# A change to a kernel

A Trainium2 kernel in raw Bass. Each change is traced through the code before it is run; then its result is given, and at the end why.

## The inputs

From the reference program:

~~~python
kernel_name = 'mk_prb_d2_jaxref_r8_3f05f6'
~~~

The reference program's inputs, by name, type and shape:

~~~text
L0_attn_x: float32 [2, 512, 256]
L0_attn_Wq: float32 [128, 256]
L0_attn_Wk: float32 [128, 256]
L0_attn_Wv: float32 [256, 256]
L0_attn_Wo: float32 [256, 256]
L0_ffn_gate_w: float32 [64, 256]
L0_ffn_w1: float32 [64, 176, 256]
L0_ffn_w2: float32 [64, 256, 176]
L0_ffn_w3: float32 [64, 176, 256]
L0_ffn_sw1: float32 [352, 256]
L0_ffn_sw2: float32 [256, 352]
L0_ffn_sw3: float32 [352, 256]
L1_attn_time_maa_k: float32 [1, 1, 256]
L1_attn_time_maa_v: float32 [1, 1, 256]
L1_attn_time_maa_r: float32 [1, 1, 256]
L1_attn_time_maa_g: float32 [1, 1, 256]
L1_attn_time_decay: float32 [32, 1]
L1_attn_time_faaaa: float32 [32, 1]
L1_attn_Wr: float32 [256, 256]
L1_attn_Wk: float32 [256, 256]
L1_attn_Wv: float32 [256, 256]
L1_attn_Wg: float32 [256, 256]
L1_attn_Wo: float32 [256, 256]
L1_attn_gamma: float32 [256]
L1_attn_beta: float32 [256]
L1_ffn_w_fc: float32 [640, 256]
L1_ffn_w_proj: float32 [256, 640]
~~~

## The kernel

This version passes the check below. Parts that the changes do not touch are left out, as marked.

~~~python
import numpy as np
import concourse.bass as bass
from concourse import mybir
from contextlib import ExitStack
F32 = mybir.dt.float32
BF16 = mybir.dt.bfloat16
I32 = mybir.dt.int32
U32 = mybir.dt.uint32
ALU = mybir.AluOpType
ACT = mybir.ActivationFunctionType
AX = mybir.AxisListType.X
P = 128
B, S, D = 2, 512, 256
N = B * S
NT = N // P
TPB = NT // B
DC = D // P
LN_EPS = 1e-5
H0, TOPK, DV = 128, 32, 2
Q4 = P // TOPK
HG = H0 // Q4
PARTS = 3
ROWS = PARTS * PARTS * 2 * Q4
COLS = 1 + 2 * DV
E, INTER, KSEL, CAP = 64, 176, 6, 128
SHARED = 2 * INTER
IC = INTER // 2
SROWS = [128, 128, SHARED - 256]
TAB = D + E
PAD = N + CAP
H1, HN = 32, 8
HH = P // HN
GN_EPS = 1e-5 * 144
FF = 640
FC = FF // P
CONST = {}
# ... lines 37 to 39 left out
NCONST = sum(n for _, n in CONST.values())
# ... lines 41 to 55 left out
def block_kernel(nc, x, consts, w_qk, w_v, w_gate, w_sh13, w_sh2, w_o0, w_13, w_2, maa, td_row, td_col, u_row,
# ... lines 57 to 59 left out
    tok_tab = nc.dram_tensor("tok_tab", (PAD, TAB), F32, kind="Internal").ap()
    val_tab = nc.dram_tensor("val_tab", (N * H0, DV), F32, kind="Internal").ap()
    q_dram = nc.dram_tensor("q_dram", (PARTS, 2 * Q4, B, HG, S), BF16, kind="Internal").ap()
    k_dram = nc.dram_tensor("k_dram", (PARTS, 2, B, H0, TOPK), BF16, kind="Internal").ap()
    routed = [nc.dram_tensor(f"routed{i}", (PAD, D), F32, kind="Internal").ap() for i in range(2)]
    ctx = ExitStack()
    with ctx:
        def sb(name, shape, dt=F32):
            return ctx.enter_context(nc.sbuf_tensor(name, shape, dt))
        def sem(name):
            return ctx.enter_context(nc.semaphore(name))
        xs = sb("xs", [P, NT, D])
        xn = sb("xn", [P, NT, TAB])
# ... lines 73 to 84 left out
        def const(name):
            at, n = CONST[name]
            return cst[:, at:at + n]
        ident = const("ident")
        BIGW = 44000
        big = sb("big", [P, BIGW])
        used = [0]
        def carve(words, rows=P, at=None):
            start = used[0] if at is None else at
            if at is None:
                used[0] += words
            assert start + words <= BIGW, (start, words)
            return big[0:rows, start:start + words]
        def v3(ap, a, n):
            return ap.rearrange("p (a n) -> p a n", a=a)
# ... lines 100 to 129 left out
        sk = carve(B * HG * P // 2, ROWS).bitcast(BF16).rearrange("p (g n) -> p g n", g=B * HG)
        sk_all = carve(B * HG * P // 2, at=sk_at)
        racc = [v3(carve(NT * D, at=sk_at + i * NT * D), NT, D) for i in range(2)]
        ex_at = used[0]
        ex = v3(carve(4 * S), 4, S)
        avT = carve(S)
        sgb = v3(carve(3 * S, at=ex_at), 3, S)
        W13 = DC * 2 * INTER
        ring_at = used[0]
        carve(4 * (W13 + 2 * D))
        w13r = [v3(carve(W13, at=ring_at + r * (W13 + 2 * D)), DC, 2 * INTER) for r in range(4)]
        w2r = [v3(carve(2 * D, IC, at=ring_at + r * (W13 + 2 * D) + W13), 2, D) for r in range(4)]
        q32 = v3(carve(2 * N, at=ring_at), 2, N)
        qrest = v3(carve(2 * N, at=ring_at + 2 * N), 2, N)
        nat_at = used[0]
        carve(NT * D + S + 2 * CAP)
        vnat = v3(carve(NT * D, at=nat_at), NT, D)
        slotk = carve(S, at=nat_at + NT * D)
        slots = carve(CAP, at=nat_at + NT * D + S)
        slotr = carve(CAP, at=nat_at + NT * D + S + CAP)
        qmask = v3(carve(NT * H0), NT, H0)
        hs = v3(carve(3 * N), 3, N)
        sidx = carve(E).bitcast(I32)
        rt8 = v3(carve(NT * 8), NT, 8)
# ... lines 154 to 176 left out
        edrow = carve(H1)
# ... lines 178 to 199 left out
        wmask = carve(H1 * P).rearrange("p (h n) -> p h n", h=H1)
        assert used[0] <= moe_at, (used[0], moe_at)
        PS = [ctx.enter_context(nc.psum_tensor(f"ps{i}", [P, 512], F32)) for i in range(8)]
# ... lines 203 to 225 left out
        s_gate = sem("gates_ready")
# ... lines 227 to 236 left out
        s_qmp = sem("qT_in_psum")
# ... lines 238 to 240 left out
        s_hs = sem("shared_hidden_ready")
        s_tab = sem("token_table_stored")
        s_vtab = sem("value_table_stored")
# ... lines 244 to 248 left out
        s_vg = sem("values_gathered")
# ... lines 250 to 261 left out
        s_sc = [sem(f"routed_added{i}") for i in range(2)]
        s_vpr = sem("values_placed")
        s_lp = sem("attn_logits_in_psum")
# ... lines 265 to 271 left out
        s_racc = sem("routed_loaded")
# ... lines 273 to 281 left out
        s_tsum = sem("thresholds_ready")
# ... lines 283 to 285 left out
        s_wm1 = sem("decay_tables_exp")
# ... lines 287 to 320 left out
        s_o = sem("out_ready")
        s_out = sem("out_stored")
        s_dve = sem("vector_chain")
        NPAIR = 3 * B
        NG = B * 8
        LAST = NG - 1
        oT_at = [(), (0, 1, 2), (3, 4, 5), (6, 7)]
        SLOTS = 4
        UNITS = B * TPB * 2
        block = ctx.enter_context(nc.Block())
        @block.sync
        def _(sp):
            for b in range(B):
# ... lines 334 to 344 left out
            sp.wait_ge(s_fill, 1)
            sp.dma_start(tok_tab[N:PAD, :], zero).then_inc(s_tab, 16)
            sp.wait_ge(s_v, NT)
            sp.dma_start(val_tab.rearrange("(t p h) d -> p t (h d)", p=P, h=H0), vnat).then_inc(s_vtab, 16)
            sp.wait_ge(s_qpart, 2)
            for side in range(2):
                for h4 in range(Q4):
                    for a in range(PARTS):
                        sp.dma_start(q_dram[a, side * Q4 + h4, :, :, :].rearrange("b g n -> g b n"),
                                     qparts[HG * h4:HG * (h4 + 1), side, a, :].rearrange("p (b n) -> p b n", b=B))\
                          .then_inc(s_qst, 16)
            def weights(u, group):
                sp.dma_start(w13r[u].rearrange("p c n -> p (c n)").unsqueeze(1), w13_v[u, :, group, :])\
                  .then_inc(s_wm[u], 16)
                sp.dma_start(w2r[u].rearrange("p c n -> p (c n)").unsqueeze(1), w2_v[u, :, group, :])\
                  .then_inc(s_wm[u], 16)
            w13_v = w_13.rearrange("(g u) p c n -> u p g (c n)", u=SLOTS)
            w2_v = w_2.rearrange("(g u) p c n -> u p g (c n)", u=SLOTS)
            sp.wait_ge(s_qmp, 2)
            for u in range(SLOTS):
                weights(u, slice(0, 1))
            sp.wait_ge(s_gate, 1)
            sp.dma_start(tok_tab[0:N, :].rearrange("(t p) d -> p t d", p=P), xn[:, :, :]).then_inc(s_tab, 16)
            sp.wait_ge(s_dk, 1)
            for b in range(B):
                for side in range(2):
                    n = (2 * b + side) * TOPK
                    sp.dma_start(k_dram[:, side, b, :, :].rearrange("a h j -> h a j"), dkparts[:, :, n:n + TOPK])\
                      .then_inc(s_kst, 16)
            sp.wait_ge(s_kst, 16 * 2 * B)
            sp.wait_ge(s_fill, 2)
            for side in range(2):
                for h4 in range(Q4):
                    for b in range(B):
                        first = side * Q4 + h4
                        sp.dma_start(sk[first:first + 17:8, b * HG:(b + 1) * HG, TOPK * h4:TOPK * (h4 + 1)],
                                     k_dram[:, side, b, HG * h4:HG * (h4 + 1), :]).then_inc(s_skl, 16)
            sp.wait_ge(s_skl, 16 * 2 * Q4 * B)
# ... lines 383 to 387 left out
            def q_rows(group):
                for a in range(PARTS):
                    for ap in range(PARTS):
                        first = (a * PARTS + ap) * 2 * Q4
                        sp.dma_start(qx[first:first + 2 * Q4, :, :].rearrange("r c n -> r (c n)").unsqueeze(1),
                                     q_v[a, :, group, :]).then_inc(s_qxl, 16)
            sp.wait_ge(s_qst, 16 * 2 * PARTS * Q4)
            q_rows(slice(0, 1))
            sp.wait_ge(s_lp, 4)
            q_rows(slice(1, 2))
            def next_weights(g, u, group):
                sp.wait_ge(s_yp, g * SLOTS + (u - SLOTS + 1))
                weights(u, group)
            with sp.Fori(1, E // SLOTS - 1) as g:
                for u in range(SLOTS):
                    next_weights(g, u, bass.ds(g, 1))
                    if u == 1:
                        sp.wait_ge(s_lp, g * 4 + 4)
                        q_rows(bass.ds(g + 1, 1))
            for u in range(SLOTS):
                next_weights(E // SLOTS - 1, u, slice(E // SLOTS - 1, E // SLOTS))
            sp.wait_ge(s_y, E + 1)
            sp.dma_start(w5, w_rkvgo).then_inc(s_w5, 16)
            sp.dma_start(edrow, td_row.partition_broadcast(P)).then_inc(s_l1c, 16)
            sp.dma_start(urow, u_row.partition_broadcast(P)).then_inc(s_l1c, 16)
            sp.dma_start(edcol, td_col).then_inc(s_l1c, 16)
            sp.dma_start(maat, maa).then_inc(s_l1c, 16)
            sp.dma_start(gb[:, 0, :], gamma.partition_broadcast(P)).then_inc(s_gb, 16)
            sp.dma_start(gb[:, 1, :], beta.partition_broadcast(P)).then_inc(s_gb, 16)
            sp.wait_ge(s_lp, NG * 4)
            for i in range(2):
                sp.wait_ge(s_sc[i], 16 * (1 + E // 2))
                sp.dma_start(racc[i], routed[i][0:N, :].rearrange("(t p) d -> p t d", p=P)).then_inc(s_racc, 16)
            for t in range(NT):
                sp.wait_ge(s_o, t + 1)
                sp.dma_start(out_v[:, t, :], xs[:, t, :]).then_inc(s_out, 16)
            sp.wait_ge(s_out, 16 * NT)
        @block.gpsimd
        def _(pool):
# ... lines 427 to 436 left out
            for i in range(2):
                nc.gpsimd.dma_start(routed[i].rearrange("(r p) d -> p r d", p=P),
                                    zero[:, 0:D].rearrange("p (a d) -> p a d", a=1).broadcast_to([P, PAD // P, D]))\
                  .then_inc(s_sc[i], 16)
            def rsqrt(n, half):
                t = slice(half * TPB, (half + 1) * TPB)
                pool.wait_ge(s_var, B * n + half + 1)
                nc.gpsimd.tensor_tensor(rstd[:, 1, t], rstd[:, 0, t], rsm[:, 2, t], ALU.pow).then_inc(s_rstd, 1)
# ... lines 445 to 451 left out
            for side in range(2):
                nc.gpsimd.tensor_tensor(qparts[:, side, 2, :], qrest[:, side, :], qparts[:, side, 1, :], ALU.subtract)\
                  .then_inc(s_qpart, 1)
            def value_gather(n):
                group, rest = divmod(n, 8)
                if n == NV // B:
                    pool.wait_ge(s_vidx, 2)
                side, c = divmod(rest, 4)
                b, g4 = divmod(group, 8)
                col = (2 * b + side) * HG + 4 * g4 + c
                nc.gpsimd.indirect_dma_start(vals[:, group, side, c, :], None, val_tab,
                                             bass.IndirectOffsetOnAxis(ap=vidxT[:, col:col + 1], axis=0))\
                  .then_inc(s_vg if n >= 8 else s_vg0, 16)
            def token_gather(e):
                if e >= SLOTS:
                    pool.wait_ge(s_y, e - SLOTS + 2)
                nc.gpsimd.indirect_dma_start(xe[:, e % SLOTS, :], None, tok_tab,
                                             bass.IndirectOffsetOnAxis(ap=sidx[:, e:e + 1], axis=0))\
                  .then_inc(s_xe[e % SLOTS], 16)
            def routed_add(e):
                pool.wait_ge(s_y, e + 2)
                pool.wait_ge(s_sc[e % 2], 16 * (1 + e // 2))
                nc.gpsimd.indirect_dma_start(routed[e % 2], bass.IndirectOffsetOnAxis(ap=sidx[:, e:e + 1], axis=0),
                                             ye[:, e % 2, :], None, compute_op=ALU.add)\
                  .then_inc(s_sc[e % 2], 16)
            NV = B * 2 * HG
            FIRST = 44
            pool.wait_ge(s_vidx, 1)
            pool.wait_ge(s_vtab, 16)
            done = 0
            while done < FIRST:
                value_gather(done)
                done += 1
            pool.wait_ge(s_sidx, 1)
            pool.wait_ge(s_tab, 32)
            for e in range(3):
                token_gather(e)
            for e in range(E):
                if e + 3 < E:
                    token_gather(e + 3)
                for _ in range(2 if e % 2 else 1):
                    if done < NV:
                        value_gather(done)
                        done += 1
                routed_add(e)
            assert done == NV
            for half in range(B):
                rsqrt(1, half)
            pool.wait_ge(s_wm1, 1)
            nc.gpsimd.affine_select(out=wmask, in_=wmask, compare_op=ALU.is_ge, fill=0.0, base=-1,
                                    pattern=[[0, H1], [1, P]], channel_multiplier=-1).then_inc(s_wmc, 1)
            pool.wait_ge(s_xn, NT + 1)
            nc.gpsimd.memset(kq, 0.0).then_inc(s_wmc, 1)
# ... lines 505 to 514 left out
        def _(act):
            def xnT_copies(base, tiles=range(NT)):
                for t in tiles:
                    act.wait_ge(s_xnTp, base + t + 1)
                    nc.scalar.activation(xnT[:, :, t * P:(t + 1) * P],
                                         PS[t % 2][:, 0:D].rearrange("p (c n) -> p c n", c=DC), ACT.Copy)\
                      .then_inc(s_xnT, 1)
            xnT_copies(0)
            act.wait_ge(s_kp, 1)
            for b in range(B):
                nc.scalar.activation(keys[:, b, 0, :], PS[2 + b][:, ::-1], ACT.Copy)
                nc.scalar.activation(keys[:, b, 1, :], PS[2 + b][:, :], ACT.Copy, scale=-1.0).then_inc(s_keys, 1)
            act.wait_ge(s_qp, 1)
            for b in range(B):
# ... lines 529 to 539 left out
            act.wait_ge(s_lgs, 1)
            nc.scalar.activation(sc[:, :, 0:E], lg, ACT.Exp).then_inc(s_lge, 1)
            for k in range(2):
                act.wait_ge(s_qmp, k + 1)
                nc.scalar.activation(qmask[:, 4 * k:4 * k + 4, :], PS[k][:, :].rearrange("p (t h) -> p t h", t=4),
                                     ACT.Sign).then_inc(s_qm, 1)
# ... lines 546 to 548 left out
            act.wait_ge(s_abs, 1)
            nc.scalar.activation(absd, w_pj1.rearrange("p c n -> p (c n)"), ACT.Abs, accum_out=tsum[:, 1:2])\
              .then_inc(s_abs, 1)
            def shared_tanh(i):
                rows = SROWS[i // B]
                act.wait_ge(s_shp, i + 1)
                if i < 3:
                    nc.scalar.activation(sh1[0:rows, i, :], PS[2 * i][0:rows, :], ACT.Copy)
                    nc.scalar.activation(hs[0:rows, i // B, (i % B) * S:(i % B + 1) * S], PS[2 * i + 1][0:rows, :],
                                         ACT.Copy)
                nc.scalar.activation((sga, sgb)[i // 3][0:rows, i % 3, :], PS[2 * (i % 3)][0:rows, :], ACT.Tanh,
                                     scale=0.5).then_inc(s_sht, 1)
            act.wait_ge(s_skTp, 1)
            nc.scalar.activation(slotk, PS[6][:, :], ACT.Copy).then_inc(s_skT, 1)
# ... lines 563 to 566 left out
            def tokens_in(e, u):
                act.wait_ge(s_xeTp, e + 1)
                nc.scalar.activation(xeT[:, u % 2, :, :], PS[0][:, 0:D].rearrange("p (c n) -> p c n", c=DC),
                                     ACT.Copy).then_inc(s_xeT, 1)
            def tanh(e, u):
                act.wait_ge(s_hp, e + 1)
                nc.scalar.activation(th[:, u % 2, :], PS[1][:, 0:INTER], ACT.Tanh, scale=0.5).then_inc(s_th, 1)
            def scale_out(e, u, free, gate):
                act.wait_ge(s_yp, e + 1)
                act.wait_ge(s_sc[u % 2], free)
                nc.scalar.activation(ye[:, u % 2, :], PS[3][:, 0:D], ACT.Copy, scale=gate).then_inc(s_y, 1)
            def exps(g, u):
                for c in (2 * u, 2 * u + 1):
                    act.wait_ge(s_lp, g * 4 + (c + 1))
                    nc.scalar.activation(ex[:, c, :], PS[4 + c % 2][:, :], ACT.Exp).then_inc(s_ex, 1)
            def place_values(g, group, first=False):
                if first:
                    act.wait_ge(s_vg0, 128)
                else:
                    act.wait_ge(s_vg, (g - 1) * 128 + 128)
                for h4 in range(Q4):
                    r = slice(32 * h4, 32 * h4 + 32)
                    c = COLS * h4 + 1
                    last = nc.scalar.activation(
                        vps[r, :, c:c + 2 * DV].rearrange("p g (s d) -> p s g d", s=2),
                        vals[r, group, :, :, :].rearrange("p k s g d -> p (k s) g d"), ACT.Copy)
                    if first and h4 == 0:
                        last.then_inc(s_y, 1)
                last.then_inc(s_vpr, 1)
            def unit(g, u, gate, group):
                if g is LAST:
                    for t in oT_at[u]:
                        oT_copy(t)
                elif u < 2:
                    exps(g + 1, u)
                if g is not LAST or u + 1 < SLOTS:
                    tanh(g * SLOTS + (u + 1), u + 1)
                if g is not LAST and u == 1:
                    place_values(g + 1, group)
                if g is not LAST or u + 2 < SLOTS:
                    tokens_in(g * SLOTS + (u + 2), u)
                scale_out(g * SLOTS + u, u, g * 32 + 16 * (1 + u // 2), gate)
            def oT_copy(t):
                act.wait_ge(s_oTp, t + 1)
                nc.scalar.activation(oT[:, :, t * P:(t + 1) * P],
                                     PS[6 + t % 2][:, 0:D].rearrange("p (c n) -> p c n", c=DC),
                                     ACT.Copy).then_inc(s_oT, 1)
            act.wait_ge(s_fill, 5)
            gates = xe[:, :, D:TAB].rearrange("p r (g u) -> p r u g", u=SLOTS)
            tokens_in(0, 0)
            tanh(0, 0)
            exps(0, 0)
            exps(0, 1)
            place_values(0, slice(0, 1), first=True)
            tokens_in(1, 1)
            with act.Fori(0, LAST) as g:
                for u in range(SLOTS):
                    unit(g, u, gates[:, u, u, bass.ds(g, 1)], bass.ds(g + 1, 1))
            for u in range(SLOTS):
                unit(LAST, u, gates[:, u, u, LAST:NG], None)
            act.wait_ge(s_l1c, 64)
            nc.scalar.activation(edrow, edrow, ACT.Exp).then_inc(s_ed, 1)
            nc.scalar.activation(edcol, edcol, ACT.Exp).then_inc(s_ed, 1)
            act.wait_ge(s_edn, 1)
            nc.scalar.activation(kdec, edrow, ACT.Exp, scale=const("jdec")).then_inc(s_kdec, 1)
            nc.scalar.activation(wall, edcol, ACT.Exp, scale=float(P))
            for f in range(2):
                nc.scalar.activation(wb[:, f, :], const("steps"), ACT.Exp, scale=edcol[:, f:f + 1])
            for b in range(B):
                xnT_copies(NT, range(b * TPB, (b + 1) * TPB))
                for f in range(FC):
                    i = b * FC + f
                    act.wait_ge(s_ffp, i + 1)
                    nc.scalar.activation(hf[:, f, b * S:(b + 1) * S], PS[2 + i % 6][:, :], ACT.Relu).then_inc(s_relu, 1)
                    if b:
                        for h in range(f * 7, min(f * 7 + 7, H1)):
                            last = nc.scalar.activation(wmask[:, h, :], const("pdist"), ACT.Exp, scale=edrow[:, h:h + 1])
            last.then_inc(s_wm1, 1)
            act.wait_ge(s_wmc, 2)
            for i in range(4):
                f, n = divmod(i, 2)
                act.wait_ge(s_kTp, i + 1)
                for q in range(4):
                    r = slice(32 * q, 32 * q + 32)
# ... lines 651 to 663 left out
            for t in range(NT):
                act.wait_ge(s_gp, t + 1)
                nc.scalar.activation(gn[:, t, :], PS[t % 4][:, 0:D], ACT.Tanh, scale=0.5).then_inc(s_gt, 1)
            for t in range(NT):
                for f in range(2):
# ... lines 669 to 683 left out
        def _(dve):
            steps = [0]
            def note(ins):
                steps[0] += 1
                ins.then_inc(s_dve, 1)
            def settle():
                dve.wait_ge(s_dve, steps[0])
            def link(ins):
                note(ins)
                settle()
            def wide(ap, *shape):
                return ap.broadcast_to([P, *shape])
            def tiles_of(half):
                return range(half * TPB, (half + 1) * TPB)
            def ln_stats(half):
                for t in tiles_of(half):
                    note(nc.vector.bn_stats(stats[:, t, :], xs[:, t, :]))
                settle()
                for t in tiles_of(half):
                    note(nc.vector.bn_aggr(mv[:, t, :], stats[:, t, :]))
                settle()
                tiles = slice(half * TPB, (half + 1) * TPB)
                nc.vector.tensor_scalar(rstd[:, 0, tiles], mv[:, tiles, 1], LN_EPS, None, ALU.add).then_inc(s_var, 1)
            def ln_apply(n, half):
                dve.wait_ge(s_rstd, B * n + half + 1)
                for t in tiles_of(half):
                    nc.vector.tensor_scalar(xn[:, t, 0:D], xs[:, t, :], mv[:, t, 0:1], rstd[:, 1, t:t + 1],
                                            ALU.subtract, ALU.mult).then_inc(s_xn, 1)
# ... lines 712 to 719 left out
            def router_shift():
                dve.wait_ge(s_lgp, 1)
                note(nc.vector.memset(sc[:, :, E:E + 2], -1.0))
                link(nc.vector.tensor_reduce(rsm[:, 0, :], lp, AX, ALU.max))
                nc.vector.tensor_tensor(lg, lp, rsm[:, 0, :].unsqueeze(2).broadcast_to([P, NT, E]), ALU.subtract)\
                  .then_inc(s_lgs, 1)
# ... lines 726 to 751 left out
            def split(src, parts):
                link(nc.vector.tensor_copy(parts[0], src))
                link(nc.vector.tensor_tensor(src, src, parts[0], ALU.subtract))
                link(nc.vector.tensor_copy(parts[1], src))
                return nc.vector.tensor_tensor(parts[2], src, parts[1], ALU.subtract)
# ... lines 757 to 774 left out
            ins.then_inc(s_skey, 1)
            nc.vector.tensor_tensor(xn[:, :, D:TAB], lg, sc[:, :, 0:E], ALU.mult).then_inc(s_gate, 1)
            dve.wait_ge(s_skT, 1)
            for r in range(CAP // 8):
# ... lines 779 to 785 left out
            link(nc.vector.tensor_scalar(nat_tmp[:, 1, :], PS[6][:, 0:E], 0.0, None, ALU.is_equal))
            link(nc.vector.tensor_tensor(nat_tmp[:, 1, :], PS[6][:, P + E:2 * P], nat_tmp[:, 1, :], ALU.mult))
            link(nc.vector.tensor_tensor(key, PS[6][:, 0:E], nat_tmp[:, 1, :], ALU.add))
            link(nc.vector.tensor_scalar(nat_tmp[:, 1, :], key, 0.0, const("slot"), ALU.is_equal, ALU.mult))
            link(nc.vector.tensor_scalar(key, key, -1.0, float(N), ALU.mult, ALU.add))
            nc.vector.tensor_tensor(sidx, key, nat_tmp[:, 1, :], ALU.add).then_inc(s_sidx, 1)
            for i in range(NPAIR):
                rows, k = SROWS[i // B], 2 * (i % 3)
                h = hs[0:rows, i // B, (i % B) * S:(i % B + 1) * S]
                dve.wait_ge(s_sht, i + 1)
                if i < 3:
                    g = sga[0:rows, i, :]
                    link(nc.vector.scalar_tensor_tensor(g, g, 1.0, sh1[0:rows, i, :], ALU.add, ALU.mult))
                    nc.vector.scalar_tensor_tensor(h, g, 0.5, h, ALU.mult, ALU.mult).then_inc(s_hs, 1)
                else:
                    link(nc.vector.scalar_tensor_tensor(h, sgb[0:rows, i - 3, :], 1.0, PS[k][0:rows, :],
                                                        ALU.add, ALU.mult))
                    nc.vector.scalar_tensor_tensor(h, h, 0.5, PS[k + 1][0:rows, :], ALU.mult, ALU.mult)\
                      .then_inc(s_hs, 1)
            dve.wait_ge(s_absp, 1)
            link(nc.vector.tensor_scalar(tsum[:, 2:4], PS[7][:, 0:2], 1.0 / (FF * D), 1e-5, ALU.mult, ALU.max))
            link(nc.vector.tensor_scalar(tsum[:, 4:6], tsum[:, 2:4], 0.7, None, ALU.mult))
            link(nc.vector.tensor_scalar(tsum[:, 6:8], tsum[:, 4:6], -1.0, None, ALU.mult))
            nc.vector.tensor_scalar(tsum[:, 2:4], tsum[:, 2:4], -1.0, None, ALU.mult).then_inc(s_tsum, 1)
            dve.wait_ge(s_tsum, 1)
            def hidden(e, u):
                dve.wait_ge(s_th, e + 1)
                nc.vector.scalar_tensor_tensor(ge[:, u % 2, :], th[:, u % 2, :], 1.0, PS[1][:, 0:INTER],
                                               ALU.add, ALU.mult).then_inc(s_ge, 1)
                dve.wait_ge(s_ge, e + 1)
                nc.vector.scalar_tensor_tensor(hm[:, u % 2, :], ge[:, u % 2, :], 0.5,
                                               PS[1][:, INTER:2 * INTER], ALU.mult, ALU.mult).then_inc(s_hm, 1)
            def hidden_T(e, u):
                dve.wait_ge(s_hTp, e + 1)
                nc.vector.tensor_copy(heT[:, u % 2, :, :], PS[2][0:IC, 0:2 * P].rearrange("p (c n) -> p c n", c=2))\
                  .then_inc(s_hT, 1)
            def out_copy(g):
                dve.wait_ge(s_av, g + 1)
                nc.vector.tensor_copy(avT, PS[6][:, :]).then_inc(s_avT, 1)
            NORM = 9
            def normalise(b, g, k):
                dve.wait_ge(s_natp, g + 1)
                tiles = slice(b * TPB, (b + 1) * TPB)
                nat = PS[7][:, :].rearrange("p (t c m) -> p t c m", t=TPB, c=4)
                def part(i):
                    return nat[:, :, :, i:i + 3 * COLS + 1:COLS]
                def of_group(ap):
                    return ap.rearrange("p t (a g c) -> p t g c a", a=Q4, c=4)[:, tiles, k, :, :]\
                             .rearrange("p t g c a -> p t (g c) a")
                sel = of_group(qmask)
                o = [of_group(onat[:, :, d::DV]) for d in range(DV)]
                w, w_top, w_bottom, w_more = [den[:, i] for i in range(4)]
                V = nc.vector
                for step, (make, settled) in enumerate((
                        (lambda: V.reciprocal(w, part(0)), 0),
                        (lambda: V.tensor_tensor(w_top, w, sel, ALU.mult), 1),
                        (lambda: V.tensor_tensor(w_bottom, w, w_top, ALU.subtract), 2),
                        (lambda: V.tensor_tensor(o[0], part(1), w_top, ALU.mult), 2),
                        (lambda: V.tensor_tensor(o[1], part(2), w_top, ALU.mult), 2),
                        (lambda: V.tensor_tensor(w, part(3), w_bottom, ALU.mult), 3),
                        (lambda: V.tensor_tensor(w_more, part(4), w_bottom, ALU.mult), 3),
                        (lambda: V.tensor_tensor(o[0], o[0], w, ALU.add), 6),
                        (lambda: V.tensor_tensor(o[1], o[1], w_more, ALU.add), 7))):
                    if settled:
                        dve.wait_ge(s_nrm, g * NORM + settled)
                    make().then_inc(s_nrm, 1)
            ff_w = [w.rearrange("p c n -> p (c n)").rearrange("p (k n) -> p k n", k=8) for w in (w_fc1, w_pj1)]
            def ternary(b, g, col):
                w = ff_w[b][:, col, :].rearrange("p k n -> p (k n)")
                for step, make in enumerate((
                        lambda: nc.vector.tensor_scalar(tern_t, w, tsum[:, 4 + b:5 + b], None, ALU.is_gt),
                        lambda: nc.vector.scalar_tensor_tensor(tern_t, w, tsum[:, 6 + b:7 + b], tern_t,
                                                               ALU.is_lt, ALU.subtract),
                        lambda: nc.vector.scalar_tensor_tensor(tern_t, tern_t, tsum[:, 2 + b:3 + b], w,
                                                               ALU.mult, ALU.subtract),
                        lambda: nc.vector.tensor_tensor(w, tern_t, w, ALU.add))):
                    make().then_inc(s_tern, 1)
                    dve.wait_ge(s_tern, g * 4 + (step + 1))
            def x1_add(t):
                dve.wait_ge(s_x1p, t + 1)
                nc.vector.tensor_tensor(xs[:, t, :], PS[4 + t % 2][:, 0:D], xs[:, t, :], ALU.add).then_inc(s_x1, 1)
            def group(g, b, k):
                for u in range(SLOTS):
                    hidden_T(g * SLOTS + u, u)
                    if g is not LAST and u == 2:
                        out_copy(g + 1)
                    if g is not LAST or u + 1 < SLOTS:
                        hidden(g * SLOTS + (u + 1), u + 1)
                    if u == 0:
                        normalise(b, g, k)
                    if u == 1:
                        ternary(b, g, k)
            hidden(0, 0)
            out_copy(0)
            with dve.Fori(0, 8) as k:
                group(k, 0, bass.ds(k, 1))
            with dve.Fori(0, 7) as k:
                group(k + 8, 1, bass.ds(k, 1))
            group(LAST, 1, slice(7, 8))
            def routed_adds(half):
                tiles = slice(half * TPB, (half + 1) * TPB)
                for i in range(2):
                    link(nc.vector.tensor_tensor(xs[:, tiles, :], xs[:, tiles, :], racc[i][:, tiles, :], ALU.add))
            for t in range(TPB + 2):
                x1_add(t)
            dve.wait_ge(s_x1, TPB + 2)
            dve.wait_ge(s_racc, 32)
            routed_adds(0)
            ln_stats(0)
            for t in range(TPB + 2, NT):
                x1_add(t)
            dve.wait_ge(s_x1, NT)
            routed_adds(1)
            ln_apply(1, 0)
            ln_stats(1)
            ln_apply(1, 1)
            dve.wait_ge(s_ed, 2)
            note(nc.vector.tensor_scalar(edrow, edrow, 1e30, -1.0, ALU.min, ALU.mult))
            nc.vector.tensor_scalar(edcol, edcol, 1e30, -1.0, ALU.min, ALU.mult).then_inc(s_edn, 1)
            def square(i):
                dve.wait_ge(s_relu, i + 1)
                h = hf[:, i % FC, (i // FC) * S:(i // FC + 1) * S]
                nc.vector.tensor_tensor(h, h, h, ALU.mult).then_inc(s_sq, 1)
# ... lines 909 to 917 left out
            def mixture(k):
                for c in range(DC):
                    ins = nc.vector.scalar_tensor_tensor(mix[:, k % 2, c * N:(c + 1) * N], dif[:, c, :],
                                                         maat[:, 2 * k + c:2 * k + c + 1], xnT[:, c, :],
                                                         ALU.mult, ALU.add)
                    if c < DC - 1:
                        note(ins)
                ins.then_inc(s_mix, 1)
# ... lines 926 to 960 left out
            def state_update(u):
                f = u % 2
                dve.wait_ge(s_kvp, (u // 8) * 6 + u % 8 + 1)
                link(nc.vector.tensor_tensor(kvt, PS[6][:, 0:P], const("heads"), ALU.mult))
                nc.vector.scalar_tensor_tensor(state[:, f, :], state[:, f, :], wall[:, f:f + 1], kvt,
                                               ALU.mult, ALU.add).then_inc(s_st, 1)
# ... lines 967 to 1025 left out
        def _(pe):
            def product(o, pairs):
                for n, (w, m) in enumerate(pairs):
                    last = nc.tensor.matmul(o, w, m, start=(n == 0), stop=(n == len(pairs) - 1))
                return last
            def transposes(src, bank, done):
                for c in range(DC):
                    last = nc.tensor.transpose(bank[:, c * P:(c + 1) * P], src[:, c * P:(c + 1) * P], ident)
                last.then_inc(done, 1)
            def xn_transposes(base, tiles=range(NT)):
                for t in tiles:
                    pe.wait_ge(s_xn, base + t + 1)
                    if base + t >= 2:
                        pe.wait_ge(s_xnT, base + t - 1)
                    transposes(xn[:, t, 0:D], PS[t % 2], s_xnTp)
            def tok(t):
                return slice(t * P, (t + 1) * P)
            def half(b):
                return slice(b * S, (b + 1) * S)
# ... lines 1045 to 1073 left out
            def shared_up(i):
                rows, c0 = SROWS[i // B], P * (i // B)
                if i >= 3:
                    pe.wait_ge(s_sht, i - 2)
                for k in range(2):
                    last = product(PS[2 * (i % 3) + k][0:rows, :],
                                   [(wsh13[:, c, k * SHARED + c0:k * SHARED + c0 + rows], xnT[:, c, half(i % B)])
                                    for c in range(DC)])
                last.then_inc(s_shp, 1)
# ... lines 1083 to 1095 left out
            def tokens_T(u, gathered):
                pe.wait_ge(s_xe[u % SLOTS], gathered)
                transposes(xe[:, u % SLOTS, 0:D], PS[0], s_xeTp)
            def up(e, u, loaded):
                pe.wait_ge(s_wm[u % SLOTS], loaded)
                pe.wait_ge(s_xeT, e + 1)
                product(PS[1][:, 0:2 * INTER],
                        [(xeT[:, u % 2, c, :], w13r[u % SLOTS][:, c, :]) for c in range(DC)]).then_inc(s_hp, 1)
            def hidden_T(e, u):
                pe.wait_ge(s_hm, e + 1)
                for c in range(2):
                    last = nc.tensor.transpose(PS[2][0:IC, c * P:(c + 1) * P],
                                               hm[:, u % 2, c * IC:(c + 1) * IC], ident)
                last.then_inc(s_hTp, 1)
            def down(e, u):
                pe.wait_ge(s_hT, e + 1)
                product(PS[3][:, 0:D], [(heT[:, u % 2, c, :], w2r[u % SLOTS][:, c, :]) for c in range(2)])\
                    .then_inc(s_yp, 1)
            sk_v = sk.rearrange("p (g c) n -> p c g n", c=4)
            def logits(g, c, group):
                if c == 0:
                    pe.wait_ge(s_qxl, g * (16 * PARTS * PARTS) + 16 * PARTS * PARTS)
                if c >= 2:
                    pe.wait_ge(s_ex, g * 4 + (c - 1))
                nc.tensor.matmul(PS[4 + c % 2][:, :], sk_v[:, c, group, :].rearrange("p g n -> p (g n)"), qx[:, c, :],
                                 start=True, stop=True).then_inc(s_lp, 1)
            def weighted(g):
                pe.wait_ge(s_vpr, g + 1)
                pe.wait_ge(s_ex, g * 4 + 4)
                for c in range(4):
                    last = nc.tensor.matmul(PS[6][32 * c:32 * c + 32, :], vps[:, c, :], ex[:, c, :],
                                            start=True, stop=True, skip_group_check=True)
                last.then_inc(s_av, 1)
            def to_natural(g):
                pe.wait_ge(s_avT, g + 1)
                for t in range(TPB):
                    last = nc.tensor.transpose(PS[7][:, tok(t)], avT[:, tok(t)], ident)
                last.then_inc(s_natp, 1)
            def oT_transposes(t):
                if t == 0:
                    pe.wait_ge(s_nrm, 9 * NG)
                if t >= 2:
                    pe.wait_ge(s_oT, t - 1)
                transposes(onat[:, t, :], PS[6 + t % 2], s_oTp)
            def x1_product(t):
                pe.wait_ge(s_oT, t + 1)
                if t >= 2:
                    pe.wait_ge(s_x1, t - 1)
                product(PS[4 + t % 2][:, 0:D],
                        [(oT[:, c, tok(t)], wo0[:, c, :]) for c in range(DC)] +
                        [(hs[0:SROWS[c], c, tok(t)], wsh2[0:SROWS[c], c, :]) for c in range(3)]).then_inc(s_x1p, 1)
            def unit(g, u, group):
                e = g * SLOTS + u
                if g is not LAST or u + 1 < SLOTS:
                    tokens_T(u + 1, g * 16 + 16 * (1 + (u + 1) // SLOTS))
                if g is LAST:
                    for t in oT_at[u]:
                        oT_transposes(t)
                    if u == 3:
                        pe.wait_ge(s_wo0, 16)
                        x1_product(0)
                        x1_product(1)
                elif u < 2:
                    logits(g + 1, 2 * u, group)
                    logits(g + 1, 2 * u + 1, group)
                elif u == 2:
                    weighted(g + 1)
                else:
                    to_natural(g + 1)
                hidden_T(e, u)
                if g is not LAST or u + 1 < SLOTS:
                    up(g * SLOTS + (u + 1), u + 1, g * 32 + 32 * (1 + (u + 1) // SLOTS))
                pe.wait_ge(s_y, e + 1)
                down(e, u)
            pe.wait_ge(s_tsum, 1)
            tokens_T(0, 16)
            up(0, 0, 32)
            pe.wait_ge(s_skl, 16 * (2 * Q4 * B + PARTS - 1))
            for c in range(4):
                logits(0, c, slice(0, 1))
            weighted(0)
            to_natural(0)
            with pe.Fori(0, LAST) as g:
                for u in range(SLOTS):
                    unit(g, u, bass.ds(g + 1, 1))
            for u in range(SLOTS):
                unit(LAST, u, None)
            for t in range(2, NT):
                x1_product(t)
            for b in range(B):
                xn_transposes(NT, range(b * TPB, (b + 1) * TPB))
                pe.wait_ge(s_xnT, NT + (b + 1) * TPB)
                if b == 0:
                    pe.wait_ge(s_y, E + 1)
                    pe.wait_ge(s_x1, NT)
                    pe.wait_ge(s_tern, 4 * NG)
                for f in range(FC):
                    i = b * FC + f
# ... lines 1194 to 1198 left out
            def mixed(k, c, cols):
                return mix[:, k % 2, c * N + cols.start:c * N + cols.stop]
            def project_T(k, w, bank_free, done):
                for i in range(4):
                    f, n = divmod(i, 2)
                    bank_free(i)
                    product(PS[i][:, :], [(w5[:, w, c, f * P:(f + 1) * P], mixed(k, c, half(n))) for c in range(DC)])\
                        .then_inc(done, 1)
            def project(k, w, bank, bank_free, done):
                for t in range(NT):
                    bank_free(t)
                    product(PS[bank + t % 4][:, 0:D], [(mixed(k, c, tok(t)), w5[:, w, c, :]) for c in range(DC)])\
                        .then_inc(done, 1)
            pe.wait_ge(s_w5, 16)
            pe.wait_ge(s_relu, 2 * FC)
# ... lines 1214 to 1224 left out
            def v_bank(t):
                pe.wait_ge(s_x2, min(t + 5, NT))
                if t >= 4:
                    pe.wait_ge(s_v1, t - 3)
            pe.wait_ge(s_mix, 3)
            project(2, 2, 4, v_bank, s_v1p)
            def g_bank(t):
                if t < 4:
                    pe.wait_ge(s_rq, t + 1)
                    pe.wait_ge(s_rw, t + 1)
                else:
                    pe.wait_ge(s_g, t - 3)
            pe.wait_ge(s_mix, 4)
            project(3, 3, 0, g_bank, s_gp)
            def scores(u):
                t, f = divmod(u, 2)
                for q in range(4):
                    a = 4 * u + q
                    if a >= 4:
                        pe.wait_ge(s_a1, a - 3)
                    nc.tensor.matmul(PS[q][:, :], kq[:, f, q, tok(t)], rq[:, f, :, tok(t)], start=True, stop=True)\
                      .then_inc(s_a1p, 1)
# ... lines 1247 to 1263 left out
            def state_product(u):
                t, f = divmod(u, 2)
                b, g = divmod(t, TPB)
                if g < TPB - 1:
                    n = 6 * b + 2 * g + f
                    if n:
                        pe.wait_ge(s_st, n + b + (1 if n % 6 else 0))
                    nc.tensor.matmul(PS[6][:, 0:P], kn[:, t, f * P:(f + 1) * P], vn[:, t, f * P:(f + 1) * P],
                                     start=True, stop=True).then_inc(s_kvp, 1)
            def y_natural(t):
                pe.wait_ge(s_yT, 2 * t + 2)
                if t >= 1:
                    pe.wait_ge(s_yn, t)
                for f in range(2):
                    last = nc.tensor.transpose(PS[7][:, f * P:(f + 1) * P], yTs[:, f, 0:P], ident)
                last.then_inc(s_ynp, 1)
# ... lines 1280 to 1308 left out
def kernel(**inputs):
# ... lines 1310 to 1312 left out
    def chunks(w):
        c = w.shape[0] // P
        return np.ascontiguousarray(w.reshape(c, P, w.shape[1]).transpose(1, 0, 2))
# ... lines 1316 to 1343 left out
    args = [nc.dram_tensor(k, v.shape, mybir.dt.from_np(v.dtype), kind="ExternalInput").ap() for k, v in arrays.items()]
    out = nc.dram_tensor("out", (B, S, D), F32, kind="ExternalOutput").ap()
# ... lines 1346 to 1349 left out
~~~

## The check

Each version is built for the chip and then run in the instruction-level simulator with its race detector on. The run must end, and the outputs must be finite and agree with the reference within bounds. A version can fail by a data race, a semaphore race, a deadlock, NaN or inf, wrong values, a read of memory that it has not written, or a refusal by the build. The simulator fills memory that was never written with NaN and refuses most reads of bytes that still belong to an earlier tile.

## Change 1, to the kernel above

~~~diff
--- before.py
+++ after.py
@@ -133,7 +133,6 @@
         ex_at = used[0]
         ex = v3(carve(4 * S), 4, S)
         avT = carve(S)
-        sgb = v3(carve(3 * S, at=ex_at), 3, S)
         W13 = DC * 2 * INTER
         ring_at = used[0]
         carve(4 * (W13 + 2 * D))
@@ -144,6 +143,7 @@
         nat_at = used[0]
         carve(NT * D + S + 2 * CAP)
         vnat = v3(carve(NT * D, at=nat_at), NT, D)
+        sgb = v3(carve(3 * S, at=nat_at), 3, S)
         slotk = carve(S, at=nat_at + NT * D)
         slots = carve(CAP, at=nat_at + NT * D + S)
         slotr = carve(CAP, at=nat_at + NT * D + S + CAP)
@@ -324,6 +324,7 @@
         NPAIR = 3 * B
         NG = B * 8
         LAST = NG - 1
+        x1_at = [(), (), (0,), (1, 2, 3)]
         oT_at = [(), (0, 1, 2), (3, 4, 5), (6, 7)]
         SLOTS = 4
         UNITS = B * TPB * 2
@@ -360,11 +361,6 @@
                   .then_inc(s_wm[u], 16)
             w13_v = w_13.rearrange("(g u) p c n -> u p g (c n)", u=SLOTS)
             w2_v = w_2.rearrange("(g u) p c n -> u p g (c n)", u=SLOTS)
-            sp.wait_ge(s_qmp, 2)
-            for u in range(SLOTS):
-                weights(u, slice(0, 1))
-            sp.wait_ge(s_gate, 1)
-            sp.dma_start(tok_tab[0:N, :].rearrange("(t p) d -> p t d", p=P), xn[:, :, :]).then_inc(s_tab, 16)
             sp.wait_ge(s_dk, 1)
             for b in range(B):
                 for side in range(2):
@@ -373,6 +369,8 @@
                       .then_inc(s_kst, 16)
             sp.wait_ge(s_kst, 16 * 2 * B)
             sp.wait_ge(s_fill, 2)
+            sp.wait_ge(s_gate, 1)
+            sp.dma_start(tok_tab[0:N, :].rearrange("(t p) d -> p t d", p=P), xn[:, :, :]).then_inc(s_tab, 16)
             for side in range(2):
                 for h4 in range(Q4):
                     for b in range(B):
@@ -393,6 +391,9 @@
                                      q_v[a, :, group, :]).then_inc(s_qxl, 16)
             sp.wait_ge(s_qst, 16 * 2 * PARTS * Q4)
             q_rows(slice(0, 1))
+            sp.wait_ge(s_qmp, 2)
+            for u in range(SLOTS):
+                weights(u, slice(0, 1))
             sp.wait_ge(s_lp, 4)
             q_rows(slice(1, 2))
             def next_weights(g, u, group):
@@ -406,6 +407,10 @@
                         q_rows(bass.ds(g + 1, 1))
             for u in range(SLOTS):
                 next_weights(E // SLOTS - 1, u, slice(E // SLOTS - 1, E // SLOTS))
+            sp.wait_ge(s_lp, NG * 4)
+            for i in range(2):
+                sp.wait_ge(s_sc[i], 16 * (1 + E // 2))
+                sp.dma_start(racc[i], routed[i][0:N, :].rearrange("(t p) d -> p t d", p=P)).then_inc(s_racc, 16)
             sp.wait_ge(s_y, E + 1)
             sp.dma_start(w5, w_rkvgo).then_inc(s_w5, 16)
             sp.dma_start(edrow, td_row.partition_broadcast(P)).then_inc(s_l1c, 16)
@@ -414,10 +419,6 @@
             sp.dma_start(maat, maa).then_inc(s_l1c, 16)
             sp.dma_start(gb[:, 0, :], gamma.partition_broadcast(P)).then_inc(s_gb, 16)
             sp.dma_start(gb[:, 1, :], beta.partition_broadcast(P)).then_inc(s_gb, 16)
-            sp.wait_ge(s_lp, NG * 4)
-            for i in range(2):
-                sp.wait_ge(s_sc[i], 16 * (1 + E // 2))
-                sp.dma_start(racc[i], routed[i][0:N, :].rearrange("(t p) d -> p t d", p=P)).then_inc(s_racc, 16)
             for t in range(NT):
                 sp.wait_ge(s_o, t + 1)
                 sp.dma_start(out_v[:, t, :], xs[:, t, :]).then_inc(s_out, 16)
@@ -475,7 +476,7 @@
                                              ye[:, e % 2, :], None, compute_op=ALU.add)\
                   .then_inc(s_sc[e % 2], 16)
             NV = B * 2 * HG
-            FIRST = 44
+            FIRST, SECOND = 44, 58
             pool.wait_ge(s_vidx, 1)
             pool.wait_ge(s_vtab, 16)
             done = 0
@@ -486,10 +487,13 @@
             pool.wait_ge(s_tab, 32)
             for e in range(3):
                 token_gather(e)
+            while done < SECOND:
+                value_gather(done)
+                done += 1
             for e in range(E):
                 if e + 3 < E:
                     token_gather(e + 3)
-                for _ in range(2 if e % 2 else 1):
+                for _ in range(2 if e % 8 == 1 else 1):
                     if done < NV:
                         value_gather(done)
                         done += 1
@@ -552,6 +556,8 @@
             def shared_tanh(i):
                 rows = SROWS[i // B]
                 act.wait_ge(s_shp, i + 1)
+                if i == 3:
+                    act.wait_ge(s_vtab, 16)
                 if i < 3:
                     nc.scalar.activation(sh1[0:rows, i, :], PS[2 * i][0:rows, :], ACT.Copy)
                     nc.scalar.activation(hs[0:rows, i // B, (i % B) * S:(i % B + 1) * S], PS[2 * i + 1][0:rows, :],
@@ -613,11 +619,11 @@
                                      ACT.Copy).then_inc(s_oT, 1)
             act.wait_ge(s_fill, 5)
             gates = xe[:, :, D:TAB].rearrange("p r (g u) -> p r u g", u=SLOTS)
+            place_values(0, slice(0, 1), first=True)
+            exps(0, 0)
+            exps(0, 1)
             tokens_in(0, 0)
             tanh(0, 0)
-            exps(0, 0)
-            exps(0, 1)
-            place_values(0, slice(0, 1), first=True)
             tokens_in(1, 1)
             with act.Fori(0, LAST) as g:
                 for u in range(SLOTS):
@@ -638,10 +644,10 @@
                     i = b * FC + f
                     act.wait_ge(s_ffp, i + 1)
                     nc.scalar.activation(hf[:, f, b * S:(b + 1) * S], PS[2 + i % 6][:, :], ACT.Relu).then_inc(s_relu, 1)
-                    if b:
-                        for h in range(f * 7, min(f * 7 + 7, H1)):
-                            last = nc.scalar.activation(wmask[:, h, :], const("pdist"), ACT.Exp, scale=edrow[:, h:h + 1])
-            last.then_inc(s_wm1, 1)
+                    for h in range(4 * i, min(4 * i + 4, H1)):
+                        last = nc.scalar.activation(wmask[:, h, :], const("pdist"), ACT.Exp, scale=edrow[:, h:h + 1])
+                        if h == H1 - 1:
+                            last.then_inc(s_wm1, 1)
             act.wait_ge(s_wmc, 2)
             for i in range(4):
                 f, n = divmod(i, 2)
@@ -789,7 +795,7 @@
             link(nc.vector.tensor_scalar(nat_tmp[:, 1, :], key, 0.0, const("slot"), ALU.is_equal, ALU.mult))
             link(nc.vector.tensor_scalar(key, key, -1.0, float(N), ALU.mult, ALU.add))
             nc.vector.tensor_tensor(sidx, key, nat_tmp[:, 1, :], ALU.add).then_inc(s_sidx, 1)
-            for i in range(NPAIR):
+            def shared_hidden(i):
                 rows, k = SROWS[i // B], 2 * (i % 3)
                 h = hs[0:rows, i // B, (i % B) * S:(i % B + 1) * S]
                 dve.wait_ge(s_sht, i + 1)
@@ -802,12 +808,16 @@
                                                         ALU.add, ALU.mult))
                     nc.vector.scalar_tensor_tensor(h, h, 0.5, PS[k + 1][0:rows, :], ALU.mult, ALU.mult)\
                       .then_inc(s_hs, 1)
+            for i in range(3, NPAIR):
+                shared_hidden(i)
             dve.wait_ge(s_absp, 1)
             link(nc.vector.tensor_scalar(tsum[:, 2:4], PS[7][:, 0:2], 1.0 / (FF * D), 1e-5, ALU.mult, ALU.max))
             link(nc.vector.tensor_scalar(tsum[:, 4:6], tsum[:, 2:4], 0.7, None, ALU.mult))
             link(nc.vector.tensor_scalar(tsum[:, 6:8], tsum[:, 4:6], -1.0, None, ALU.mult))
             nc.vector.tensor_scalar(tsum[:, 2:4], tsum[:, 2:4], -1.0, None, ALU.mult).then_inc(s_tsum, 1)
             dve.wait_ge(s_tsum, 1)
+            for i in range(3):
+                shared_hidden(i)
             def hidden(e, u):
                 dve.wait_ge(s_th, e + 1)
                 nc.vector.scalar_tensor_tensor(ge[:, u % 2, :], th[:, u % 2, :], 1.0, PS[1][:, 0:INTER],
@@ -866,6 +876,9 @@
                 nc.vector.tensor_tensor(xs[:, t, :], PS[4 + t % 2][:, 0:D], xs[:, t, :], ALU.add).then_inc(s_x1, 1)
             def group(g, b, k):
                 for u in range(SLOTS):
+                    if g is LAST and u == 3:
+                        for t in range(3):
+                            x1_add(t)
                     hidden_T(g * SLOTS + u, u)
                     if g is not LAST and u == 2:
                         out_copy(g + 1)
@@ -875,8 +888,8 @@
                         normalise(b, g, k)
                     if u == 1:
                         ternary(b, g, k)
+            out_copy(0)
             hidden(0, 0)
-            out_copy(0)
             with dve.Fori(0, 8) as k:
                 group(k, 0, bass.ds(k, 1))
             with dve.Fori(0, 7) as k:
@@ -886,7 +899,7 @@
                 tiles = slice(half * TPB, (half + 1) * TPB)
                 for i in range(2):
                     link(nc.vector.tensor_tensor(xs[:, tiles, :], xs[:, tiles, :], racc[i][:, tiles, :], ALU.add))
-            for t in range(TPB + 2):
+            for t in range(3, TPB + 2):
                 x1_add(t)
             dve.wait_ge(s_x1, TPB + 2)
             dve.wait_ge(s_racc, 32)
@@ -895,8 +908,8 @@
             for t in range(TPB + 2, NT):
                 x1_add(t)
             dve.wait_ge(s_x1, NT)
+            ln_apply(1, 0)
             routed_adds(1)
-            ln_apply(1, 0)
             ln_stats(1)
             ln_apply(1, 1)
             dve.wait_ge(s_ed, 2)
@@ -1151,10 +1164,10 @@
                 if g is LAST:
                     for t in oT_at[u]:
                         oT_transposes(t)
-                    if u == 3:
+                    if u == 2:
                         pe.wait_ge(s_wo0, 16)
-                        x1_product(0)
-                        x1_product(1)
+                    for t in x1_at[u]:
+                        x1_product(t)
                 elif u < 2:
                     logits(g + 1, 2 * u, group)
                     logits(g + 1, 2 * u + 1, group)
@@ -1167,20 +1180,21 @@
                     up(g * SLOTS + (u + 1), u + 1, g * 32 + 32 * (1 + (u + 1) // SLOTS))
                 pe.wait_ge(s_y, e + 1)
                 down(e, u)
-            pe.wait_ge(s_tsum, 1)
-            tokens_T(0, 16)
-            up(0, 0, 32)
+            pe.wait_ge(s_hs, 3)
             pe.wait_ge(s_skl, 16 * (2 * Q4 * B + PARTS - 1))
             for c in range(4):
                 logits(0, c, slice(0, 1))
+            tokens_T(0, 16)
             weighted(0)
+            up(0, 0, 32)
+            pe.wait_ge(s_tsum, 1)
             to_natural(0)
             with pe.Fori(0, LAST) as g:
                 for u in range(SLOTS):
                     unit(g, u, bass.ds(g + 1, 1))
             for u in range(SLOTS):
                 unit(LAST, u, None)
-            for t in range(2, NT):
+            for t in range(4, NT):
                 x1_product(t)
             for b in range(B):
                 xn_transposes(NT, range(b * TPB, (b + 1) * TPB))
~~~

### Trace

Step 1. Hunks in order.
- `sgb` moves from `ex_at` to `nat_at`, onto the first 1536 words of `vnat`.
- `x1_at` is new.
- SP: the first `weights` loads move behind `q_rows(slice(0, 1))`. The `tok_tab` store moves behind the `s_kst` and `s_fill` waits. The `racc` loads move ahead of the `s_y` wait and `w5`.
- Pool: `FIRST, SECOND = 44, 58`, 14 value gathers are added after three token gathers, and extra gathers come at `e % 8 == 1` instead of at odd `e` (`s_vg`).
- ACT: `s_vtab` wait at i == 3. Prologue order becomes place_values, exps, tokens_in, tanh. `wmask` rows are spread over i = 0..7, with `s_wm1` on h == 31.
- DVE: shared pairs 3..5 run before the thresholds, and 0..2 after. Three `x1_add` calls move into the last group. `out_copy(0)` goes ahead of `hidden(0, 0)`. `ln_apply(1, 0)` goes ahead of `routed_adds(1)`.
- PE: `s_hs` 3 is the first wait, `s_tsum` moves before `to_natural(0)`, and x1 products 0..3 move into units 2 and 3.

Step 2. `sgb` over `vnat`. Does the store of `vnat` finish before ACT writes? `sp.dma_start(val_tab..., vnat).then_inc(s_vtab, 16)` is the reader, and ACT now has `act.wait_ge(s_vtab, 16)` at i == 3, the first `sgb` write. A DMA's full 16 means its data has landed, so its reads are over. 3*512 = 1536 words lie within NT*D = 2048, so `slotk` is not touched. The location of `nat_tmp` is left out.

Step 3. SP order. Can the moved `s_gate` wait stall? Its increment follows `s_skey` on DVE and precedes the `s_skT` wait. The passing order met it before `s_dk`, so it needs nothing that SP issued after it there, and the `weights` loads that now stand behind it are waited for only in PE's `up`, behind `s_hs` 3. `weights` still waits `s_qmp` 2. `q_rows(slice(1, 2))` waits `s_lp` 4. The logits that supply it need `s_qxl` 144 from the first `q_rows`, already issued. No cycle is visible here.

Step 4. `racc` covers 2*2048 = 4096 words, exactly `sk` (64*64). Its load keeps `s_lp` NG*4 and `s_sc[i]` 16*33, so every logits read and every routed add is done. The earlier position is ordered.

Step 5. PE prologue banks. `s_hs` now counts pairs 3, 4, 5 first, which read PS[0] to PS[5]. DVE issues these after `sidx`, whose chain read PS[6]. `pe.wait_ge(s_hs, 3)` therefore precedes the writes to PS[4], PS[5], PS[6], PS[0] and PS[1]. PS[7] is read by the thresholds, and `to_natural(0)` waits `s_tsum`. Pairs 0..2 read only `sga`, `sh1` and `hs`; the places of `sga` and `sh1` are left out.

Step 6. Prologue waits. ACT place_values needs `s_vg0` 128, given by the first 8 gathers. exps needs `s_lp`, and logits c = 2, 3 need `s_ex` 1, 2 from ACT. tokens_in needs `s_xeTp` 1, which PE gives after the logits. DVE `out_copy(0)` needs `s_av` 1, which PE gives without needing anything that DVE issues after it. up(0) needs `s_xeT` 1, which ACT gives. This advances.

Step 7. Pool gathers. Do the fewer gathers keep up with ACT's demand? NV = 2*2*32 = 128, eight per group, each +16. ACT in `unit(g, 1)` runs `place_values(g + 1, group)`, which waits `s_vg` for g*128 + 128. `s_vg` counts only n >= 8, so this needs 8(g+1) such gathers, or done >= 8(g+2) in all.

After it in the same unit come `tokens_in` and `scale_out(4g+1)`. So while ACT sits in that wait, `s_y` is 1 (from the first place_values) plus scale_out 0..4g, which is 4g+2.

Pool in iteration e issues `token_gather(e + 3)`, its value gathers, then `routed_add(e)` with `pool.wait_ge(s_y, e + 2)`. For e = 4g+1 that wait is 4g+3, one more than ACT can give. Pool therefore stops at the end of iteration 4g+1. By then it has issued 58 + (4g+2) + extras, the extras being the values of e in 1, 9, 17, ... up to 4g+1.

Step 8. Trips by hand.
- g = 0: e = 1, 58 + 2 + 1 = 61, need 16.
- g = 7: e = 29, 58 + 30 + 4 = 92, need 72.
- g = 11: e = 45, 58 + 46 + 6 = 110, need 104.
- g = 12: e = 49, 58 + 50 + 7 = 115, need 112.
- g = 13: e = 53, 58 + 54 + 7 = 119, need 120.
- g = 14: e = 57, 58 + 58 + 8 = 124, need 128.

At g = 13 `place_values(14)` waits `s_vg` 13*128 + 128 = 1792. Gathers 8..118 give 111*16 = 1776. The missing one is n = 119, issued by Pool in iteration 54.

Step 9. Can Pool reach iteration 54? `token_gather(56)` waits `s_y` 54, which holds (scale_out 0..52 plus 1). `routed_add(53)` waits `s_y` 55, which needs `scale_out(53)`. ACT issues that after place_values(14) in `unit(13, 1)`. Pool's waits stand in its program order, so gather 119 cannot pass. ACT waits for Pool and Pool waits for ACT. No other value gather is printed, and SP's `s_y` E + 1 = 65 agrees with 64 scale_outs plus one.

For comparison, the old schedule at g = 13 gave 44 + 54 + 27 = 125 against 120, and at g = 14 reached all 128. The count model fits the passing code.

Step 10. The `assert done == NV` holds at build time (58 + 72 = 130, capped at 128), so the build does not notice.

Step 11. Last group. PE unit 2 runs `x1_product(0)` after the `s_wo0` wait. Unit 3 runs 1, 2, 3. Product 2 waits `s_x1` 1 and product 3 waits `s_x1` 2. DVE issues `x1_add(0..2)` before `hidden_T(63)`, and they need `s_x1p` 1..3, so there is no cycle. Product 4 waits `s_x1` 3, which is covered.

Step 12. `ln_apply(1, 0)` ahead of `routed_adds(1)`: could ACT overwrite `racc` early? ACT's later writes stand behind `act.wait_ge(s_edn, 1)`, which DVE gives after both. `wmask` h = 28..31 falls at i = 7 and increments `s_wm1` once. Its overlays are left out.

Step 13. The printed orders for banks and buffers hold. The value-gather schedule is short by one at g = 13 on every timing, since both waits are in program order and the counts are fixed. No earlier fault is established. The forecast is that the run stops with ACT on `s_vg` and Pool on `s_y`.

Verdict before the run: it deadlocks (chance of passing: 3 in 100).

### Result

The version failed with a semaphore race.

~~~text
SemaphoreRace: Activation (I-4139) waits for semaphore $147 values_gathered >= 1664, which can be met by Pool (I-1077) (incremented it to 1664) and also by Pool (I-1104) (incremented it to 1712): on hardware the wait may pass after either.
~~~

## Trying a fix

ACT's wait for 1664 on `s_vg` is `place_values(13)` in `unit(12, 1)`. Since `s_vg` starts at n = 8, Pool I-1077 is gather 111 (104*16) and I-1104 is gather 114 (107*16). With extras only at `e % 8 == 1`, 111 goes out in iteration 47 and 114 in iteration 49, ahead of `routed_add(49)`, whose `s_y` wait would follow ACT's. Before 114, Pool has waited only for routed add 46, so nothing orders 114 after 111 or after the wait. The old rate put 111 in iteration 45. Steps 7 to 9 found a stall at g = 13 from the same line, not this race. A repair can issue counted gathers several iterations earlier; the rate line serves every group, whereas another Pool wait would add a stall.

~~~diff
--- before.py
+++ after.py
@@ -494,5 +494,5 @@
                 if e + 3 < E:
                     token_gather(e + 3)
-                for _ in range(2 if e % 8 == 1 else 1):
+                for _ in range(2 if e % 2 else 1):
                     if done < NV:
                         value_gather(done)
~~~

With 58 ahead and two gathers at odd e, 111 goes out in iteration 35 and all 128 by iteration 46, before the waits of g = 12, 13 and 14. The stall at g = 13 goes too. Gather 64 meets its `s_vidx` wait in iteration 4 instead of 5, likely harmless. The remaining risk is a fault in the last group or the moved layer-one work, which the failing run never reached. Chance of passing: 77 in 100.

The patched version passed the check.

The run confirms that the old rate with 58 gathers ahead cures the race; the g = 13 stall is absent too. The patched version was not run on a chip. "Pool has waited only for routed add 46" is false: `routed_add(48)` also waited for `s_y` 50, which still does not cover gather 111. "Several iterations earlier" overstates what the reported wait needs: gather 111 in iteration 46 would be ahead of token gather 50. Gather 127 at g = 14 is the one that has to move by four iterations. "Likely harmless" guessed at left-out lines, and "would add a stall" is untested. The patch gives up the thinner extras; `SECOND` stays.

## Why change 1 failed

The Trainium skill's DMA page says that DMAs in flight on one semaphore can fill each other's counts. It also says that all 16 engines raise the semaphore of a DMA from Pool, each after its own earlier writes. ACT therefore has proof only of gathers issued ahead of token gather 50, which `tanh(50)` needs: 58 + 47 + 6 = 111 against 112. A chip is harmed too: ACT may copy `vals` early. The first kernel had 114 against 112, then 120 against 120; its last wait needed every gather.

The trace in hindsight. Step 8 went wrong at "g = 12: e = 49, 58 + 50 + 7 = 115, need 112". The sum is right, but it counts gathers issued, and the step assumed that a surplus is safe. Uncounted gathers in flight beside a counted one not known to be complete make the wait ambiguous. The needed count was of gathers ahead of token gather 4g+2, in iteration 4g-1: 107 against 104 at g = 11, but one too few at g = 12. Step 9's "The count model fits the passing code" tested only issue counts, and step 13's "No earlier fault is established" followed from that.

The deadlock of steps 7 to 9 recounts correctly: at g = 13 the printed waits allow 119 gathers against 120. It lies one group behind the reported race, and the failing run stopped before it. The patched version does not have it: 58 + 47 + 23 = 128, so all gathers are issued by iteration 46, which also puts them all ahead of token gather 50.

To carry over. When a change thins out DMAs that share one completion semaphore, count at each partial wait the DMAs already proven complete through other waits, as well as those issued. If the proven count falls short, the wait is ambiguous when an extra increment is ordered neither after the wait nor after the increments that the wait counts.
